# A change to a kernel

A Trainium2 kernel in raw Bass. Each change is traced through the code before it is run; then its result is given, and at the end why.

## The inputs

From the reference program:

~~~python
kernel_name = 'mk_seq_postln_d1_jaxref_r8_44db34'
~~~

The reference program's inputs, by name, type and shape:

~~~text
L0_attn_hidden_states: float32 [2, 1024, 512]
L0_attn_up_w: float32 [128, 512]
L0_attn_gate_w: float32 [128, 512]
L0_attn_local_point: float32 [128]
L0_attn_local_approx_output: float32 [512, 128]
L0_attn_fuse_weight: float32 [512, 128, 6]
L0_attn_discount_factor: float32 [6]
L0_attn_ffn_gate_w: float32 [1248, 512]
L0_attn_ffn_up_w: float32 [1248, 512]
L0_attn_ffn_down_w: float32 [512, 1248]
L0_ffn_c1_w: float32 [16, 512]
L0_ffn_c2_w: float32 [1792, 16]
L0_ffn_w1: float32 [1792, 512]
L0_ffn_w2t: float32 [1792, 512]
~~~

## The kernel

This version passes the check below. Parts that the changes do not touch are left out, as marked.

~~~python
from contextlib import ExitStack, contextmanager
import concourse.bass as bass
from concourse import mybir
F32 = mybir.dt.float32
F16 = mybir.dt.float16
BF16 = mybir.dt.bfloat16
I32 = mybir.dt.int32
U8 = mybir.dt.uint8
ALU = mybir.AluOpType
ACT = mybir.ActivationFunctionType
AX = mybir.AxisListType
P = 128
TOKENS, H, S, G = 2048, 512, 128, 6
# ... lines 14 to 16 left out
GT = 512
GROUPS = TOKENS // GT
TPG = GT // P
# ... lines 20 to 26 left out
PB = PICK_COLS // SPARSITY
# ... lines 28 to 35 left out
TERMS = G + 1
RING = 3
XT_AT = W2_AT
FUSE_AT = XT_AT + 2 * KC * GT
UG_AT = FUSE_AT + (TERMS + 1) * H
TERM_AT = UG_AT + KC * 2 * S
THIRD_XT_AT = TERM_AT + TERMS * GT
assert THIRD_XT_AT + KC * GT <= W1_AT - W1_SLOT
# ... lines 44 to 52 left out
        self.engine, self.sem, self.base, self.n = engine, sem, 0, 0
# ... lines 54 to 66 left out
def program(nc, x, x_t, ug_t, point, discount, fuse_t, w1_all, c1_t, c2_rep, w2_all, consts, out):
    ctx = ExitStack()
    with ctx:
        def sb(name, shape, dt):
            return ctx.enter_context(nc.sbuf_tensor(name, shape, dt))
        def sem(name):
            return ctx.enter_context(nc.semaphore(name))
# ... lines 74 to 76 left out
        xs = sb("xs", [P, GROUPS * 2 * KC * GT], F16)
        work = sb("work", [P, 2 * 3072], F16)
        work32 = work[:, :].bitcast(F32)
# ... lines 80 to 107 left out
        t_exp, t_scale, t_inv, t_in = small[:, 8:12], small[:, 12:16], small[:, 16:20], small[:, 20:24]
        f_part, f_max, f_exp, f_scale, f_inv = small[:, 4:8], small[:, 27:28], small[:, 28:29], small[:, 29:30], small[:, 30:31]
        fuse_scale = small[:, 31:31 + TERMS]
        u_max, d_max, d_two, k_two, factor_max, silu_first = [small[:, i:i + 1] for i in range(38, 44)]
        def words(at, n):
            return big32[:, at:at + n]
        xt = [words(at, KC * GT) for at in (XT_AT, XT_AT + KC * GT, THIRD_XT_AT)]
        fuse_raw = [words(FUSE_AT + (m + 1) * H, H) for m in range(TERMS)]
        ug = words(UG_AT, KC * 2 * S)
        def fuse_part(m, part):
            at = 2 * (FUSE_AT + m * H) + part * H
            return big16[:, at:at + H]
        def term_part(m, part, a=0, n=GT):
            at = 2 * (TERM_AT + m * GT) + part * GT + a
            return big16[:, at:at + n]
        term = [work32[:, i * GT:(i + 1) * GT] for i in range(RING)]
        delta_size = work32[:, RING * GT:(RING + 1) * GT]
        w1_raw = words(W1_AT - W1_SLOT, C1 * W1_SLOT)
        w2_raw = words(W2_AT + W2_SHIFT, C2 * W2_SLOT)
        def w1_part(s, k, part):
            at = 2 * W1_AT + k * 2 * H + part * H
            return lambda a, n: big16[:, bass.ds(s * (2 * W1_SLOT) + (at + a), n)]
        def w2_part(c, k, part):
            at = 2 * W2_AT + k * 2 * H + part * H
            return lambda a, n: big16[:, bass.ds(c * (2 * W2_SLOT) + (at + a), n)]
        def x_part16(g, part, kc, a=0, n=GT):
            return xs[:, bass.ds(g * (2 * KC * GT) + ((part * KC + kc) * GT + a), n)]
# ... lines 135 to 140 stand in the diff
        c1_raw = spare_x(GROUPS - 1, 0, 2 * KC * RANK).bitcast(F32).rearrange("p (k r) -> p k r", k=KC)
        c2_round = spare_x(GROUPS - 1, 2 * KC * P, F2).bitcast(BF16)
        a32 = AUX_AT
        x1_part = [big16[:, 2 * a32 + i * H:2 * a32 + (i + 1) * H] for i in range(2)]
        a16 = 2 * (a32 + H)
        z_sum, z_rest = words(a32 + H, RANK), words(a32 + H + RANK, RANK)
        z_split = big16[:, a16 + 256:a16 + 384].bitcast(BF16)
        z_stack = big16[:, a16 + 512:a16 + 640].bitcast(BF16)
        hit = [big16[:, a16 + 640 + i * PICK_COLS:a16 + 640 + (i + 1) * PICK_COLS] for i in range(2)]
        rank = [big16[:, a16 + 1536 + i * PICK_COLS:a16 + 1536 + (i + 1) * PICK_COLS] for i in range(2)]
        block_max = [words(a32 + H + 1216 + i * 16, PB) for i in range(2)]
        winner = big16[:, a16 + 2496:a16 + 2496 + 2 * P]
        turned = big16[:, a16 + 2752:a16 + 2752 + P]
        assert a16 + 2752 + P <= 2 * W1_AT
        def spread(g, c):
            at = 2 * (W1_AT + 7 * W1_SLOT) + c * GT
            return big16[:, bass.ds((g % 2) * (-8 * W1_SLOT) + at, GT)]
        spread_rows = nc.dram_tensor("spread_rows", [BLOCKS, SPREAD_TILES * P], F16).ap()
        def bank(name):
            return ctx.enter_context(nc.psum_tensor(name, [P, 512], F32))
        pa, pb, pick_a, pick_b = bank("pa"), bank("pb"), bank("pick_a"), bank("pick_b")
        acc = [bank(f"acc{t}") for t in range(TPG)]
        pick_bank = [pick_a, pick_b]
        fuse_in = [sem(f"fuse_in{i}") for i in range(4)]
        vectors_in, const_in, small_in, c2_in = [sem(n) for n in ("vectors_in", "const_in", "small_in", "c2_in")]
        ug_in = [sem(f"ug_in{kc}") for kc in range(KC)]
        xt_in = [[sem(f"xt_in{g}_{kc}") for kc in range(KC)] for g in range(GROUPS)]
        rows_in = [sem(f"rows_in{g}") for g in range(GROUPS)]
        w1_in = [sem("w1_in0"), sem("w1_in1")]
        w2_in = [sem(f"w2_in{i}") for i in range(5)]
        out_done = sem("out_done")
        spread_out = sem("spread_out")
        spread_in = [sem(f"spread_in{g}") for g in range(GROUPS)]
        winner_ready, winner_turned, z_turned = sem("winner_ready"), sem("winner_turned"), sem("z_turned")
        u_ready, delta_pre_ready, taylor_ready = sem("u_ready"), sem("delta_pre_ready"), sem("taylor_ready")
        term_used, delta_sized = sem("term_used"), sem("delta_sized")
        gate_ready, up_ready, down_ready = sem("gate_ready"), sem("up_ready"), sem("down_ready")
        x1_turned, x1t_ready = sem("x1_turned"), sem("x1t_ready")
        z_ready, score_ready = sem("z_ready"), sem("score_ready")
# ... lines 180 to 186 stand in the diff
        x1_hi, c1_hi = sem("x1_hi"), sem("c1_hi")
        gate_scaled = sem("gate_scaled")
        act_lo, peak_ready, term_lo = sem("act_lo"), sem("peak_ready"), sem("term_lo")
        fuse_lo = sem("fuse_lo")
        vstep = sem("vstep")
        delta_ready, terms_ready, banks_added = sem("delta_ready"), sem("terms_ready"), sem("banks_added")
        term_scaled, fuse_scaled, c2_rest = sem("term_scaled"), sem("fuse_scaled"), sem("c2_rest")
        max_part, x_scaled, w_scaled, xlo_ready = sem("max_part"), sem("x_scaled"), sem("w_scaled"), sem("xlo_ready")
        w1_lo, w2_lo, swiglu_ready = sem("w1_lo"), sem("w2_lo"), sem("swiglu_ready")
        x1_ready, x1_lo, score_used = sem("x1_ready"), sem("x1_lo"), sem("score_used")
        z_cut = sem("z_cut")
        c1_scaled, c1_lo = sem("c1_scaled"), sem("c1_lo")
        f_scaled, t_scaled = sem("f_scaled"), sem("t_scaled")
        c2_stacked, masked, rows_out = sem("c2_stacked"), sem("masked"), sem("rows_out")
        W1_BEFORE = 2
        W1_BEFORE_UP = {(0, 0): (2, 3), (0, 1): (3, 4), (1, 0): (4, 5), (1, 1): (5, 6), (2, 0): (6, 7), (2, 1): (7, 8), (3, 0): (9, 10)}
        W1_AFTER_UP = {(2, 1): (8, 9)}
# ... lines 204 to 209 stand in the diff
        FUSE_LOADS = ((0, 2), (2, 4), (4, 6), (6, TERMS))
        def u_bank(g):
            return (pa, pick_a)[g % 2]
        def delta_bank(g):
            return (pb, pick_b)[g % 2]
        def apart(engine, passed):
            engine.sem_inc(passed, 1)
        block = ctx.enter_context(nc.Block())
        @block.sync
        def _(sp):
            def load_first(kc):
                sp.dma_start(ug[:, kc * 2 * S:(kc + 1) * 2 * S], ug_t[:, kc * 2 * S:(kc + 1) * 2 * S]).then_inc(ug_in[kc], 16)
                sp.dma_start(xt[0][:, kc * GT:(kc + 1) * GT], x_t[:, kc, 0:GT]).then_inc(xt_in[0][kc], 16)
            def load_xt(g, pieces=range(KC)):
                for kc in pieces:
                    sp.dma_start(xt[g % 3][:, kc * GT:(kc + 1) * GT], x_t[:, kc, g * GT:(g + 1) * GT]).then_inc(xt_in[g][kc], 16)
            def load_fuse(i):
                m0, m1 = FUSE_LOADS[i]
                sp.dma_start(words(FUSE_AT + (m0 + 1) * H, (m1 - m0) * H), fuse_t[:, m0 * H:m1 * H]).then_inc(fuse_in[i], 16)
            load_first(0)
            load_fuse(0)
# ... lines 231 to 268 left out
            def turn_x1(i):
                g, t = i // TPG, i % TPG
                sp.wait_ge(x1_lo, i + 1)
                for part in range(2):
                    at = (g * 2 + part) * KC * GT
                    dst = xs[:, at:at + KC * GT].rearrange("p (k t) -> p k t", k=KC)[:, :, t * P:(t + 1) * P]
# ... lines 275 to 285 left out
            def load_spread(g, blocks=range(BPC)):
                at = 2 * (W1_AT + 7 * W1_SLOT) - (g % 2) * 8 * W1_SLOT
                sp.wait_ge(spread_out, 16 * TPG * (g + 1))
                dst = big16[:, at:at + C2 * GT].rearrange("p (c t) -> p c t", c=C2)
                src = spread_rows[:, g * TPG * P:(g + 1) * TPG * P].rearrange("(c b) t -> b c t", b=BPC)
                for b in blocks:
                    sp.dma_start(dst[b * SPARSITY:(b + 1) * SPARSITY, :, :],
                                 src[b:b + 1, :, :].broadcast_to([SPARSITY, C2, GT])).then_inc(spread_in[g], 16)
            def store_rows(g):
                sp.wait_ge(rows_out, TPG * (g + 1))
                sp.dma_start(out[g * GT:(g + 1) * GT, :].rearrange("(t p) m -> p t m", p=P),
# ... lines 297 to 331 left out
        def _(pe):
# ... lines 333 to 341 left out
            def second_product(pair, j, weights, first, last, done=None, free=None):
                for t in range(TPG):
# ... lines 344 to 347 left out
                    for ap, wp in ((0, 0), (0, 1), (1, 0)):
                        mm = nc.tensor.matmul(acc[t][:, :], act_part(pair, j, ap, t * P, P), weights(wp)(0, H),
                                              start=(first and ap == wp), stop=(last and ap == 1))
# ... lines 351 to 360 left out
            def group_peaks(g, m):
# ... lines 362 to 366 left out
                elif g == 0 and m == G:
                    peaks(PEAK_X1, [x_part[:, 1:2], c1_part], u_bank(0))
# ... lines 369 to 374 left out
            def up_and_delta(g):
                pe.wait_ge(terms_ready, (g - 1) * G)
                products = ((u_bank(g), 0, u_ready), (delta_bank(g), S, delta_pre_ready))
                for i, (dst, col, done) in enumerate(products if g != 2 else products[::-1]):
# ... lines 379 to 383 left out
                    for kc in range(KC):
                        if i == 0:
                            pe.wait_ge(xt_in[g][kc], 16)
                        mm = nc.tensor.matmul(dst[:, :], ug_v[:, kc, col:col + S], xt[g % 3][:, kc * GT:(kc + 1) * GT],
                                              start=(kc == 0), stop=(kc == KC - 1))
                    mm.then_inc(done, 1)
            def taylor(g):
                for m in range(TERMS):
                    pe.wait_ge(term_lo, g * TERMS + m + 1)
                    if g == 0:
                        pe.wait_ge(fuse_lo, m + 1)
                    for t in range(TPG):
                        if m == 0 and g:
                            pe.wait_ge(sum_copied, (g - 1) * TPG + t + 1)
                        for tp, fp in ((0, 0), (0, 1), (1, 0)):
                            mm = nc.tensor.matmul(acc[t][:, :], term_part(m, tp, t * P, P), fuse_part(m, fp),
                                                  start=(m == 0 and tp == fp), stop=(m == G and tp == 1))
                        if m == G:
                            mm.then_inc(taylor_ready, 1)
                        if g == 0 and m == G and t == 1:
                            group_peaks(0, None)
                    if m < G:
                        mm.then_inc(term_used, 1)
                    group_peaks(g, m)
            def both_products(g, order):
                for part, kc in order:
                    dst, col, done = ((delta_bank(g), S, delta_pre_ready), (u_bank(g), 0, u_ready))[part]
                    if part == 0:
                        if g == 0:
                            pe.wait_ge(ug_in[kc], 16)
                        pe.wait_ge(xt_in[g][kc], 16)
                    mm = nc.tensor.matmul(dst[:, :], ug_v[:, kc, col:col + S], xt[g % 3][:, kc * GT:(kc + 1) * GT],
                                          start=(kc == 0), stop=(kc == KC - 1))
                    if kc == KC - 1:
                        mm.then_inc(done, 1)
# ... lines 419 to 424 stand in the diff
                    both_products(1, [(part, kc) for kc in range(KC) for part in range(2)])
                elif g + 1 < GROUPS:
                    up_and_delta(g + 1)
                taylor(g)
            def z_product(tile, g, t, dst):
                def part(at):
                    if at < KC // 2:
                        return
                    if at == KC // 2:
                        pe.wait_ge(score_used, tile * PICKS + 3)
                        pe.wait_ge(x1t_ready, tile + 2)
                    for kc in range((at - KC // 2) * 2, (at - KC // 2) * 2 + 2):
                        for xp in range(2):
                            n = (2 - xp) * RANK
                            mm = nc.tensor.matmul(dst[:, 0:n], x_part16(g, xp, kc, t * P, P),
                                                  c1_parts[:, kc * 2 * RANK:kc * 2 * RANK + n],
                                                  start=(kc == 0 and xp == 0), stop=(kc == KC - 1 and xp == 1))
                    if at == KC - 1:
                        mm.then_inc(z_ready, 1)
                return part
            def scores(tile, k, dst):
                if k == 0:
# ... lines 447 to 475 left out
            def down(g, u, kind, scored=None):
                before = g * U1 + u - 1
                for j in range(2):
                    m = before * 2 + j
                    slot = (C1 - 1 - j) - (u - 1) * 2 if kind != "last" else 1 - j
                    pe.wait_ge(act_lo, m + 1)
                    first, last = kind == "first" and j == 0, kind == "last" and j == 1
                    second_product(before, j, lambda part: w1_part(slot, 2, part), first, last,
                                   done=down_ready if last else None,
# ... lines 485 to 510 left out
            down(1, 0, "last")
            for g in range(1, GROUPS - 1):
                group1(g)
                unit1(g + 1, 0, g * TPG - 1, (g - 1, TPG - 1))
                down(g + 1, 0, "last", scored=g * TPG - 1)
            group1(GROUPS - 1)
            def second2(g, u, kind, after_first):
                before = g * U2 + u - 1
                for j in range(2):
                    c = (u - 1) * 2 + j if kind != "last" else C2 - 2 + j
                    pe.wait_ge(act_lo, N1 + before * 2 + j + 1)
                    first, last = kind == "first" and j == 0, kind == "last" and j == 1
                    second_product(before + GROUPS * U1, j, lambda part: w2_part(c, 1, part), first, last,
                                   done=sparse_ready if last else None,
# ... lines 525 to 564 left out
            for g in range(2):
# ... lines 566 to 573 left out
                unit2(g + 1, 0, none, none, none, "last")
            for g in (2, 3):
# ... lines 576 to 578 left out
                if g == 2:
                    unit2(3, 0, none, none, none, "last")
            def second_tile(unit, t, done=False):
                for j in range(2):
                    if t == 0:
                        pe.wait_ge(act_lo, N1 + unit * 2 + j + 1)
                    for ap, wp in ((0, 0), (0, 1), (1, 0)):
                        mm = nc.tensor.matmul(acc[t][:, :], act_part(unit + GROUPS * U1, j, ap, t * P, P),
# ... lines 587 to 595 left out
        def _(act):
            act.wait_ge(vectors_in, 16 * 2)
            act.activation(factor, disc_sb[:, :], ACT.Exp, scale=-1.0).then_inc(factor_ready, 1)
            def fuse_high(m):
                if m:
                    act.wait_ge(fuse_lo, m)
                act.activation(fuse_part(m, 0), fuse_raw[m], ACT.Copy, scale=fuse_scale[:, m:m + 1]).then_inc(fuse_hi, 1)
            def x_hi(g, i):
                act.wait_ge(x_scaled, g + 1)
                act.activation(xs[:, bass.ds(g * (2 * KC * GT), KC * GT)], xt[i], ACT.Copy,
                               scale=x_scale[:, bass.ds(g, 1)]).then_inc(xhi_ready, 1)
            def make_delta(g):
                act.wait_ge(delta_pre_ready, g + 1)
                if g == 0:
                    act.wait_ge(point_negated, 1)
                else:
                    act.wait_ge(terms_ready, g * G)
                act.activation(delta_size, delta_bank(g)[:, :], ACT.Abs, bias=point_sb[:, 0:1]).then_inc(delta_sized, 1)
                act.activation(delta_bank(g)[:, :], delta_bank(g)[:, :], ACT.Identity, bias=point_sb[:, 0:1]).then_inc(delta_ready, 1)
            def copy_sums(g, tiles=range(TPG)):
                for t in tiles:
                    act.wait_ge(taylor_ready, g * TPG + t + 1)
                    act.activation(rows[:, g * TPG + t, :], acc[t][:, :], ACT.Copy, scale=t_inv[:, g:g + 1]).then_inc(sum_copied, 1)
            def terms_high(g):
                act.wait_ge(u_ready, g + 1)
# ... lines 621 to 628 stand in the diff
                    else:
                        act.wait_ge(u_copied, g + 1)
                    if g and m < G:
                        act.wait_ge(term_used, (g - 1) * G + m + 1)
                    elif g:
                        act.wait_ge(taylor_ready, g * TPG)
                    act.activation(term_part(m, 0), term[n % RING], ACT.Copy).then_inc(term_hi, 1)
                    if g == 0 and m < G:
                        fuse_high(m + 1)
                    if g == 1 and m == 0:
                        x_hi(0, 0)
                    if g == 2 and m == 2:
                        x_hi(1, 1)
                    if g == 2 and m == 5:
                        act.wait_ge(c2_rest, 1)
                        act.activation(c2_round, c2_raw, ACT.Copy).then_inc(c2_cast, 1)
                    if g == 3 and m == 2:
                        copy_sums(2)
                    if g == 3 and m == 4:
                        act.wait_ge(c2_stacked, 1)
                        x_hi(2, 2)
                    if g == 3 and m == 5:
                        x_hi(3, 0)
            def w1_high(d0, d1):
                for d in range(d0, d1):
                    s = C1 - 1 - d
                    for k in range(3):
                        if d:
                            act.wait_ge(w1_lo, 3 * (d - 1) + k + 1)
                        act.activation(w1_part(s, k, 0)(0, H), w1_raw[:, s * W1_SLOT + k * H:s * W1_SLOT + (k + 1) * H],
                                       ACT.Copy, scale=w_scale[:, 0:1]).then_inc(w1_hi, 1)
            make_delta(0)
            act.wait_ge(fuse_scaled, 1)
            fuse_high(0)
# ... lines 663 to 668 left out
            act.activation(c1_hi_part, c1_raw, ACT.Copy, scale=c1_scale).then_inc(c1_hi, 1)
            act.wait_ge(c2_in, 16)
            act.activation(c2_round, c2_raw, ACT.Copy).then_inc(c2_cast, 1)
# ... lines 672 to 679 left out
            def swiglu(g, u, start=False, tile=None, slots=None):
                pair = g * U1 + u
                for j in range(2):
                    n = g * C1 + u * 2 + j
                    act.wait_ge(gate_ready, n + 1)
                    if not start:
                        act.wait_ge(act_lo, n - 1)
                    apart(act, act_passed)
                    act.activation(act32[j], pa[:, :], ACT.Silu, scale=gate_out[:, bass.ds(g, 1)]).then_inc(silu_ready, 1)
                    if slots is not None:
                        slots(0, j)
                    act.wait_ge(swiglu_ready, n + 1)
                    apart(act, act_passed)
                    act.activation(act_part(pair, j, 0), act32[j], ACT.Copy).then_inc(act_hi, 1)
                    if slots is not None:
                        slots(1, j)
                    if tile is not None and j == 0:
                        x1_high(tile)
            def x1_high(tile):
                act.wait_ge(x1_ready, tile + 1)
                act.wait_ge(x1t_ready, tile + 1)
                apart(act, act_passed)
                act.activation(x1_part[0], rows[:, bass.ds(tile, 1), :].rearrange("p a m -> p (a m)"), ACT.Copy,
                               scale=X1_SCALE).then_inc(x1_hi, 1)
            def w2_high(c0, c1):
                act.wait_ge(w_scaled, 2)
                with act.Fori(c0, c1) as c:
                    for k in range(2):
                        act.wait_ge(w2_lo, c * 2 + (k + 1))
                        apart(act, act_passed)
                        act.activation(w2_part(c, k, 0)(0, H), big32[:, bass.ds(c * W2_SLOT + (W2_AT + W2_SHIFT + k * H), H)],
                                       ACT.Copy, scale=w_scale[:, 1:2]).then_inc(w2_hi, 1)
# ... lines 712 to 725 left out
            for u in range(U1):
                swiglu(0, u, start=(u == 0), slots=prepare(u))
            swiglu(1, 0, slots=lambda at, j: prepare_w2(4 + 2 * j + at))
            act.wait_ge(w2_lo, 2 * C2 + 4)
            with act.Fori(1, GROUPS - 1) as g:
                with act.Fori(1, U1) as u:
                    swiglu(g, u, tile=g * TPG + u - (TPG + 1))
                swiglu(g + 1, 0)
            with act.Fori(1, U1) as u:
                swiglu(GROUPS - 1, u, tile=u + (GROUPS - 1) * TPG - (TPG + 1))
            def hidden(g, u, high=None):
                for j in range(2):
# ... lines 738 to 741 left out
                    act.activation(act_part(GROUPS * U1 + g * U2 + u, j, 0), act32[j], ACT.Relu, scale=HID_SCALE)
                    act.activation(act32[j], act32[j], ACT.Relu, scale=HID_SCALE).then_inc(act_hi, 1)
# ... lines 744 to 757 left out
        def _(pool):
            def low(pair, j, n):
                pool.wait_ge(act_hi, n + 1)
                nc.gpsimd.tensor_tensor(act_part(pair, j, 1), act32[j], act_part(pair, j, 0), ALU.subtract).then_inc(act_lo, 1)
            def terms_low(g):
                for m in range(0 if g else 1, TERMS):
                    n = g * TERMS + m
                    pool.wait_ge(term_hi, n + 1)
                    nc.gpsimd.tensor_tensor(term_part(m, 1), term[n % RING], term_part(m, 0), ALU.subtract).then_inc(term_lo, 1)
            def add_rows(g):
                pool.wait_ge(sum_copied, (g + 1) * TPG)
                pool.dma_start(rows[:, g * TPG:(g + 1) * TPG, :],
                               x[g * GT:(g + 1) * GT, :].rearrange("(t p) m -> p t m", p=P),
# ... lines 771 to 775 left out
            for j in range(2):
                low(0, j, j)
            add_rows(GROUPS - 1)
            with pool.Fori(1, GROUPS * (U1 + U2)) as u:
                for j in range(2):
                    low(u, j, u * 2 + j)
        @block.vector
        def _(dve):
# ... lines 784 to 789 left out
            def power_scales(m, e, s, inv, signal):
# ... lines 791 to 796 left out
                v.tensor_scalar(s, e, -1.0, float((254 + TOP) << 23), ALU.mult, ALU.add).then_inc(signal, 1)
            def take_tile(tile, t, scalar):
                r = rows[:, bass.ds(tile, 1), :].rearrange("p a m -> p (a m)")
                v.scalar_tensor_tensor(out=r, in0=acc[t][:, :], scalar=scalar, in1=r,
                                       op0=ALU.mult, op1=ALU.add).then_inc(banks_added, 1)
# ... lines 802 to 808 left out
            def rest_c2():
                dve.wait_ge(c2_cast, 1)
                v.scalar_tensor_tensor(out=c2_raw, in0=c2_round, scalar=c2_later, in1=c2_raw,
                                       op0=ALU.mult, op1=ALU.add).then_inc(c2_rest, 1)
            def stack_c2():
                dve.wait_ge(c2_cast, 2)
                v.scalar_tensor_tensor(out=c2_stack[:, :], in0=c2_round, scalar=c2_last, in1=c2_raw,
                                       op0=ALU.mult, op1=ALU.add).then_inc(c2_stacked, 1)
# ... lines 817 to 822 left out
            def w1_low(d0, d1):
                for d in range(d0, d1):
                    s = C1 - 1 - d
                    for k in range(3):
                        dve.wait_ge(w1_hi, 3 * d + k + 1)
                        v.scalar_tensor_tensor(out=w1_part(s, k, 1)(0, H), in0=w1_raw[:, s * W1_SLOT + k * H:s * W1_SLOT + (k + 1) * H],
                                               scalar=w_scale[:, 0:1], in1=w1_part(s, k, 0)(0, H),
                                               op0=ALU.mult, op1=ALU.subtract).then_inc(w1_lo, 1)
# ... lines 831 to 833 left out
            def scale_phase1_sums():
# ... lines 835 to 837 left out
                v.tensor_scalar(gate_out, x_inv, w_inv[:, 0:1], None, ALU.mult).then_inc(gate_scaled, 1)
                step(v.tensor_scalar(up_out, x_scale, w_scale[:, 0:1], 2.0 ** -59, ALU.mult, ALU.mult))
                settle()
                dve.wait_ge(gate_scaled, 1)
                step(v.scalar_tensor_tensor(out=spare, in0=gate_out, scalar=2.0 ** 59, in1=gate_out, op0=ALU.mult, op1=ALU.mult))
                settle()
                step(v.tensor_scalar(down_out, spare, w_inv[:, 0:1], None, ALU.mult))
                settle()
            def fuse_max(i):
                m0, m1 = FUSE_LOADS[i]
                dve.wait_ge(fuse_in[i], 16)
                step(v.tensor_reduce(f_part[:, i:i + 1], words(FUSE_AT + (m0 + 1) * H, (m1 - m0) * H), axis=AX.X, op=ALU.max,
                                     apply_absolute_value=True))
# ... lines 851 to 853 left out
            def scale_fuse():
# ... lines 855 to 857 left out
                step(v.scalar_tensor_tensor(out=f_max, in0=factor_max, scalar=1.0, in1=f_max, op0=ALU.max, op1=ALU.mult))
                settle()
                power_scales(f_max, f_exp, f_scale, f_inv, f_scaled)
            def spread_fuse_scale():
                dve.wait_ge(f_scaled, 1)
                step(v.tensor_copy(fuse_scale[:, 0:1], f_scale))
                v.tensor_scalar(fuse_scale[:, 1:TERMS], factor, f_scale, None, ALU.mult).then_inc(fuse_scaled, 1)
            def x_piece(g, kc):
                dve.wait_ge(xt_in[g][kc], 16)
                step(v.tensor_reduce(x_quarter[:, kc:kc + 1], xt[g % 3][:, kc * GT:(kc + 1) * GT], axis=AX.X, op=ALU.max,
# ... lines 868 to 876 left out
            def size_u(g):
                dve.wait_ge(u_ready, g + 1)
                step(v.tensor_reduce(u_max, u_bank(g)[:, :], axis=AX.X, op=ALU.max, apply_absolute_value=True))
# ... lines 880 to 882 left out
            def bound_terms(g):
                settle()
                step(v.tensor_scalar(k_two, d_max, THD, 1.0, ALU.min, ALU.max))
                step(v.tensor_tensor(d_two, d_max, d_max, ALU.mult))
                settle()
                step(v.tensor_tensor(k_two, k_two, k_two, ALU.mult))
                step(v.tensor_tensor(d_two, d_two, d_two, ALU.mult))
                settle()
                step(v.scalar_tensor_tensor(out=d_two, in0=d_two, scalar=1.0, in1=k_two, op0=ALU.max, op1=ALU.mult))
            def bound_sums(g):
                settle()
                v.scalar_tensor_tensor(out=t_part[:, g:g + 1], in0=d_two, scalar=f_inv, in1=u_max, op0=ALU.mult,
                                       op1=ALU.mult).then_inc(max_part, 1)
            def keep_delta(g):
                dve.wait_ge(delta_sized, g + 1)
                step(v.scalar_tensor_tensor(out=u_bank(g)[:, :], in0=delta_size, scalar=THD, in1=delta_bank(g)[:, :],
                                            op0=ALU.is_le, op1=ALU.mult))
            def scale_terms(g):
                if g == 1:
                    peaks(1, 1, delta_bank(0))
                else:
                    peaks(g + 1 if g else 0, 2, delta_bank(g - 1) if g else acc[TPG - 1])
                power_scales(peak[:, 0:1] if g == 1 else peak[:, 1:2], t_exp[:, g:g + 1], t_scale[:, g:g + 1], t_inv[:, g:g + 1], t_scaled)
                dve.wait_ge(t_scaled, g + 1)
# ... lines 907 to 916 stand in the diff
                    else:
# ... lines 918 to 925 stand in the diff
                    v.tensor_tensor(term[n % RING], term[(n - 1) % RING], (u_bank if m >= 5 else delta_bank)(g)[:, :],
                                    ALU.mult).then_inc(terms_ready, 1)
                    if g == 0:
                        fuse_low(m)
                    else:
                        between_terms(g, m)
            def fuse_low(m):
                dve.wait_ge(fuse_hi, m + 1)
                v.scalar_tensor_tensor(out=fuse_part(m, 1), in0=fuse_raw[m], scalar=fuse_scale[:, m:m + 1], in1=fuse_part(m, 0),
                                       op0=ALU.mult, op1=ALU.subtract).then_inc(fuse_lo, 1)
            def between_terms(g, m):
                if g == 1:
                    if m == 2:
                        x_low(0)
                    elif m == 6:
                        w1_max(0)
                        low_c1()
                elif g == 2 and m == 2:
                    rest_c2()
                elif g == 2 and m == 4:
                    w1_max(2)
                elif g == 3 and m == 2:
                    stack_c2()
                elif g == 3 and m in (3, 4, 5):
                    w1_max(m)
            def x_low(g):
                dve.wait_ge(xhi_ready, g + 1)
                lo = xs[:, ((g * 2 + 1) * KC) * GT:((g * 2 + 2) * KC) * GT]
                hi = xs[:, (g * 2 * KC) * GT:((g * 2 + 1) * KC) * GT]
                v.scalar_tensor_tensor(out=lo, in0=xt[g % 3], scalar=x_scale[:, g:g + 1], in1=hi,
                                       op0=ALU.mult, op1=ALU.subtract).then_inc(xlo_ready, 1)
            def scale_c1():
                power_scales(peak[:, 1:2], c1_exp, c1_scale, c1_inv, c1_scaled)
# ... lines 959 to 964 stand in the diff
            fuse_max(1)
            x_piece(0, 2)
            dve.wait_ge(vectors_in, 16 * 2)
            v.tensor_scalar(point_sb[:, 0:1], point_sb[:, 0:1], -1.0, None, ALU.mult).then_inc(point_negated, 1)
# ... lines 969 to 977 stand in the diff
            bound_sums(0)
            spread_fuse_scale()
            x_piece(1, 0)
            scale_terms(0)
            power_scales(peak[:, 0:1], x_exp[:, 0:1], x_scale[:, 0:1], x_inv[:, 0:1], x_scaled)
            fuse_low(0)
            make_terms(0)
            x_piece(1, 1)
            size_u(1)
            size_delta(1)
            bound_terms(1)
            bound_sums(1)
            x_piece(1, 2)
            x_piece(1, 3)
            x_whole(1)
            dve.wait_ge(small_in, 16)
            v.tensor_reduce(c1_part, c1_raw.rearrange("p k r -> p (k r)"), axis=AX.X, op=ALU.max, apply_absolute_value=True).then_inc(max_part, 1)
            scale_terms(1)
            peaks(PEAK_X1, 2, u_bank(0))
            power_scales(peak[:, 0:1], x_exp[:, 1:2], x_scale[:, 1:2], x_inv[:, 1:2], x_scaled)
            scale_c1()
# ... lines 999 to 1019 left out
            def swiglu(g, u, j):
                n = g * C1 + u * 2 + j
                dve.wait_ge(up_ready, n + 1)
                dve.wait_ge(silu_ready, n + 1)
                v.scalar_tensor_tensor(out=act32[j], in0=pb[:, :], scalar=up_out[:, bass.ds(g, 1)], in1=act32[j],
                                       op0=ALU.mult, op1=ALU.mult).then_inc(swiglu_ready, 1)
# ... lines 1026 to 1031 left out
            def moments(g, phase, tiles=range(TPG)):
                for t in tiles:
                    dve.wait_ge(banks_added, added(phase, g, t))
                    apart(dve, vector_passed)
                    step(v.bn_stats(stats[:, t, :], row(g, t)))
                if not tiles:
                    return
                settle()
                apart(dve, vector_passed)
                for t in tiles:
                    step(v.bn_aggr(mv[:, t, :], stats[:, t, :]))
            def normalise(g, signal, tiles=range(TPG), low=None):
                at = slice(tiles[0], tiles[-1] + 1)
                ve_, y_, ya_ = ve[:, at], y[:, at], ya[:, at]
                settle()
                step(v.tensor_scalar(ve_, mv[:, at, 1], EPS, None, ALU.add))
                settle()
                step(v.tensor_scalar(ya_.bitcast(I32), ve_.bitcast(I32), 1, None, ALU.logical_shift_right))
                settle()
                step(v.tensor_scalar(y_.bitcast(I32), ya_.bitcast(I32), -1.0, float(0x5F3759DF), ALU.mult, ALU.add))
                settle()
                def size(factor):
                    step(v.scalar_tensor_tensor(out=ya_, in0=y_, scalar=factor, in1=y_, op0=ALU.mult, op1=ALU.mult))
                    settle()
                    step(v.tensor_tensor(ya_, ya_, ve_, ALU.mult))
                    settle()
                def refine(term):
                    step(v.scalar_tensor_tensor(out=y_, in0=ya_, scalar=term, in1=y_, op0=ALU.add, op1=ALU.mult))
                    settle()
                size(1.0)
                step(v.scalar_tensor_tensor(out=ya_, in0=ya_, scalar=-10.0 / 3.0, in1=ya_, op0=ALU.add, op1=ALU.mult))
                settle()
                refine(5.0)
                size(-0.5 * CUBE ** 3)
                refine(1.5 * CUBE)
                for t in tiles:
                    v.tensor_scalar(row(g, t), row(g, t), mv[:, t, 0:1], y[:, t:t + 1],
                                    ALU.subtract, ALU.mult).then_inc(signal, 1)
                    if t == 1 and low is not None:
                        x1_low(low)
            CUBE = 3.0 / 8.0
            NORM_STEPS = 2 * TPG + 3 + 7
            def x1_low(tile):
                dve.wait_ge(x1_hi, tile + 1)
                v.scalar_tensor_tensor(out=x1_part[1], in0=rows[:, bass.ds(tile, 1), :].rearrange("p a m -> p (a m)"),
                                       scalar=X1_SCALE, in1=x1_part[0], op0=ALU.mult, op1=ALU.subtract).then_inc(x1_lo, 1)
            def cut_z(tile, src):
# ... lines 1079 to 1087 left out
                step(v.tensor_tensor(z_rest, z_sum, z_split[:, 0:RANK], ALU.subtract))
# ... lines 1089 to 1091 left out
                v.tensor_tensor(pieces(6, 2), wide(z_rest, 2), pieces(3, 2), ALU.subtract).then_inc(z_cut, 1)
            Z_STEPS, PICK_STEPS = 4, 3
            def pick(tile, k, src):
# ... lines 1095 to 1104 left out
                step(v.tensor_tensor(r, h, rev_wide[:, :].rearrange("p (b j) -> p b j", j=SPARSITY), ALU.mult))
                settle()
                last = v.tensor_reduce(winner[:, bass.ds((tile % 2) * P + k * PB, PB)], r, axis=AX.X, op=ALU.max)
                if k == PICKS - 1:
                    last.then_inc(winner_ready, 1)
                else:
                    step(last)
            def w2_low(c0, c1):
                dve.wait_ge(w_scaled, 2)
                with dve.Fori(c0, c1) as c:
                    for k in range(2):
                        dve.wait_ge(w2_hi, c * 2 + (k + 1))
                        v.scalar_tensor_tensor(out=w2_part(c, k, 1)(0, H), in0=big32[:, bass.ds(c * W2_SLOT + (W2_AT + W2_SHIFT + k * H), H)],
                                               scalar=w_scale[:, 1:2], in1=w2_part(c, k, 0)(0, H),
                                               op0=ALU.mult, op1=ALU.subtract).then_inc(w2_lo, 1)
# ... lines 1120 to 1127 left out
            def scale_phase2():
# ... lines 1129 to 1132 left out
                step(v.scalar_tensor_tensor(out=hid_out, in0=w_inv[:, 1:2], scalar=2.0 ** 8, in1=w_inv[:, 1:2],
                                            op0=ALU.mult, op1=ALU.mult))
            for u in range(U1):
                for j in range(2):
# ... lines 1137 to 1140 left out
                    swiglu(0, u, j)
# ... lines 1142 to 1155 left out
                    elif (u, j) == (3, 1):
                        w2_max(3)
                        w2_max(4)
                        w2_peak()
                    if u == U1 - 1:
                        w2_low(W2_PLAN[2 * j + 1], W2_PLAN[2 * j + 2])
            for j in range(2):
                w2_low(W2_PLAN[4 + 2 * j], W2_PLAN[5 + 2 * j])
                swiglu(1, 0, j)
                w2_low(W2_PLAN[5 + 2 * j], W2_PLAN[6 + 2 * j])
            dve.wait_ge(w2_lo, 2 * C2 + 4)
            step(v.tensor_scalar(winner.rearrange("p (a c) -> p a c", a=2), ident32.unsqueeze(1).broadcast_to([P, 2, P]),
                                 0.0, None, ALU.mult))
            def unit1(g, u, tile, nxt=None):
                cut_z(tile, pick_a)
                swiglu(g, u, 0)
                if nxt is not None:
                    x1_low(nxt)
                pick(tile, 0, pick_a)
                pick(tile, 1, pick_b)
                pick(tile, 2, pick_a)
                swiglu(g, u, 1)
# ... lines 1178 to 1187 stand in the diff
                    pick(last, 3, pick_b)
            def tile_units1(g):
                with steps.loop(2, U1, TILE_STEPS) as u:
                    unit1(g, u, (g - 1) * TPG + (u - 2), (g - 1) * TPG + (u - 1))
            dve.wait_ge(w2_lo, 2 * C2 + 4)
# ... lines 1193 to 1199 stand in the diff
                take(g, down_ready, down_out[:, bass.ds(g, 1)])
                first_unit1(g + 1, g * TPG - 1)
            tile_units1(GROUPS - 1)
            def mask_hidden(g, u):
                if isinstance(u, int) and u == 0:
                    dve.wait_ge(spread_in[g], 16 * BPC)
                for j in range(2):
                    n = g * C2 + u * 2 + j
                    dve.wait_ge(hid_ready, n + 1)
                    dve.wait_ge(act_lo, N1 + n - 1)
                    apart(dve, vector_passed)
                    v.scalar_tensor_tensor(out=act32[j], in0=spread(g, u * 2 + j), scalar=own_rank, in1=(pa, pb)[j][:, :],
                                           op0=ALU.is_equal, op1=ALU.mult).then_inc(masked, 1)
            tile = (GROUPS - 1) * TPG - 1
            settle()
            cut_z(tile, pick_a)
            mask_hidden(0, 0)
            pick(tile, 0, pick_a)
            pick(tile, 1, pick_b)
            take(GROUPS - 1, down_ready, down_out[:, GROUPS - 1:GROUPS])
            pick(tile, 2, pick_a)
            def first_unit(g, tile, phase, signal, low=None):
# ... lines 1222 to 1225 left out
                moments((g - 1) % GROUPS, phase)
                normalise((g - 1) % GROUPS, signal, low=low)
            for g in range(2):
                first_unit(g, g * 2 + ((GROUPS - 1) * TPG - 1), (1, 2)[g], (x1_ready, rows_out)[g], g * 2 + (GROUPS - 1) * TPG)
# ... lines 1230 to 1251 left out
            for t in range(TPG):
                take(3, sparse_ready, hid_out, [t])
                moments(3, 2, [t])
            normalise(3, rows_out)
# ... lines 1256 to 1268 left out
def kernel(L0_attn_hidden_states, L0_attn_up_w, L0_attn_gate_w, L0_attn_local_point, L0_attn_local_approx_output,
# ... lines 1270 to 1276 left out
    X = a(L0_attn_hidden_states).reshape(TOKENS, H)
# ... lines 1278 to 1309 left out
~~~

## The check

Each version is built for the chip and then run in the instruction-level simulator with its race detector on. The run must end, and the outputs must be finite and agree with the reference within bounds. A version can fail by a data race, a semaphore race, a deadlock, NaN or inf, wrong values, a read of memory that it has not written, or a refusal by the build. The simulator fills memory that was never written with NaN and refuses most reads of bytes that still belong to an earlier tile.

## Change 1, to the kernel above

~~~diff
--- before.py
+++ after.py
@@ -135,6 +135,7 @@
         act32 = [work32[:, j * GT:(j + 1) * GT] for j in range(2)]
         def act_part(pair, j, part, a=0, n=GT):
             return work[:, bass.ds((pair % 2) * (4 * GT) + (4 * GT + (2 * j + part) * GT + a), n)]
+        warm = work[:, 8 * GT:9 * GT]
         def spare_x(g, a, n):
             return xs[:, g * 2 * KC * GT + a:g * 2 * KC * GT + a + n]
         c2_raw = spare_x(GROUPS - 2, 0, 2 * F2).bitcast(F32)
@@ -180,7 +181,7 @@
         hid_ready, sparse_ready = sem("hid_ready"), sem("sparse_ready")
         factor_ready, fuse_hi, u_copied, xhi_ready = sem("factor_ready"), sem("fuse_hi"), sem("u_copied"), sem("xhi_ready")
         term_hi, c2_cast = sem("term_hi"), sem("c2_cast")
-        point_negated = sem("point_negated")
+        point_negated, warm_ready = sem("point_negated"), sem("warm_ready")
         sum_copied = sem("sum_copied")
         silu_ready, act_hi = sem("silu_ready"), sem("act_hi")
         w1_hi, w2_hi = sem("w1_hi"), sem("w2_hi")
@@ -204,6 +205,7 @@
         W2_PIECES = ((2, 5), (5, 8), (8, 12), (0, 2), (12, C2))
         W2_PLAN = (0, 1, 3, 4, 8, 9, 11, 13, C2)
         N1 = GROUPS * C1
+        WARM = 8
         def added(phase, g, t):
             return TPG * (1 + GROUPS * phase) + TPG * g + (t + 1)
         act_passed, vector_passed, tensor_passed = sem("act_passed"), sem("vector_passed"), sem("tensor_passed")
@@ -419,6 +421,9 @@
                     if g == 1 and part == 1 and kc == 1:
                         pe.wait_ge(delta_ready, 1)
                         peaks(0, [x_part[:, 0:1], t_part[:, 0:1]], acc[TPG - 1])
+            pe.wait_ge(warm_ready, 1)
+            for _ in range(WARM):
+                nc.tensor.matmul(acc[0][:, :], warm[:, 0:P], warm, start=True, stop=True)
             both_products(0, ((0, 0), (1, 0), (0, 1), (1, 1), (0, 2), (0, 3), (1, 2), (1, 3)))
             for g in range(GROUPS):
                 if g == 0:
@@ -621,8 +626,11 @@
                 act.wait_ge(term_scaled, g + 1)
                 if g:
                     act.wait_ge(term_lo, g * TERMS + 1 - RING)
+                if g == 0:
+                    act.activation(term_part(0, 0), u_bank(0)[:, :], ACT.Copy, scale=t_in[:, 0:1]).then_inc(term_hi, 1)
+                    fuse_high(1)
                 act.activation(term[g * TERMS % RING], u_bank(g)[:, :], ACT.Copy, scale=t_in[:, g:g + 1]).then_inc(u_copied, 1)
-                for m in range(TERMS):
+                for m in range(0 if g else 1, TERMS):
                     n = g * TERMS + m
                     if m:
                         act.wait_ge(terms_ready, g * G + m)
@@ -907,10 +915,13 @@
                 v.tensor_tensor(t_in[:, g:g + 1], t_scale[:, g:g + 1], f_inv, ALU.mult).then_inc(term_scaled, 1)
             def first_term_low():
                 dve.wait_ge(term_hi, 1)
-                v.tensor_tensor(term_part(0, 1), term[0], term_part(0, 0), ALU.subtract).then_inc(term_lo, 1)
+                v.scalar_tensor_tensor(out=term_part(0, 1), in0=u_bank(0)[:, :], scalar=t_in[:, 0:1], in1=term_part(0, 0),
+                                       op0=ALU.mult, op1=ALU.subtract).then_inc(term_lo, 1)
             def make_terms(g):
                 for m in range(1, TERMS):
                     n = g * TERMS + m
+                    if n == 1:
+                        first_term_low()
                     if m == 1:
                         dve.wait_ge(u_copied, g + 1)
                         dve.wait_ge(delta_ready, g + 1)
@@ -918,8 +929,6 @@
                         dve.wait_ge(terms_ready, g * G + m - 1)
                     if n >= RING:
                         dve.wait_ge(term_lo, n + 1 - RING)
-                    if n == 1:
-                        first_term_low()
                     if m == 5:
                         keep_delta(g)
                         settle()
@@ -959,6 +968,7 @@
             def low_c1():
                 dve.wait_ge(c1_hi, 1)
                 v.scalar_tensor_tensor(out=c1_lo_part, in0=c1_raw, scalar=c1_scale, in1=c1_hi_part, op0=ALU.mult, op1=ALU.subtract).then_inc(c1_lo, 1)
+            v.memset(warm, 0.0).then_inc(warm_ready, 1)
             x_piece(0, 0)
             fuse_max(0)
             x_piece(0, 1)
@@ -969,9 +979,9 @@
             size_factor()
             x_piece(0, 3)
             x_whole(0)
+            fuse_max(2)
             size_delta(0)
             bound_terms(0)
-            fuse_max(2)
             size_u(0)
             fuse_max(3)
             scale_fuse()
@@ -1178,10 +1188,17 @@
                 if nxt is not None:
                     pick(tile, 3, pick_b)
             TILE_STEPS = Z_STEPS + PICKS * PICK_STEPS - 1
-            def first_unit1(g, last=None, ahead=range(TPG), behind=()):
-                moments(g - 1, 1, ahead)
+            def first_unit1(g, last=None, halves=False):
+                if halves:
+                    swiglu(g, 1, 0)
+                    moments(g - 1, 1, (0, 1))
+                    normalise(g - 1, x1_ready, (0, 1), low=g * TPG - TPG)
+                    swiglu(g, 1, 1)
+                    moments(g - 1, 1, (2, 3))
+                    normalise(g - 1, x1_ready, (2, 3))
+                    return
+                moments(g - 1, 1)
                 swiglu(g, 1, 0)
-                moments(g - 1, 1, behind)
                 normalise(g - 1, x1_ready, low=g * TPG - TPG)
                 swiglu(g, 1, 1)
                 if last is not None:
@@ -1193,7 +1210,7 @@
             for g in range(GROUPS):
                 dve.wait_ge(rows_in[g], 16)
             take(0, down_ready, down_out[:, 0:1])
-            first_unit1(1, ahead=(), behind=range(TPG))
+            first_unit1(1, halves=True)
             with steps.loop(1, GROUPS - 1, NORM_STEPS + TPG * TILE_STEPS) as g:
                 tile_units1(g)
                 unit1(g + 1, 0, g * TPG - 1)
~~~

### Trace

1. The diff in order.
   - `warm = work[:, 8 * GT:9 * GT]`, a new F16 name on `work`.
   - New semaphore `warm_ready`, and `WARM = 8`.
   - PE: a wait on `warm_ready`, then eight matmuls into `acc[0]`.
   - ACT `terms_high(0)`: `term_part(0, 0)` comes straight from `u_bank(0)`, then `fuse_high(1)`, then the copy to `term[0]`; the loop starts at m=1.
   - DVE `first_term_low`: reads `u_bank(0)` and `t_in`, and moves ahead of the `u_copied` wait.
   - DVE: a memset of `warm`; `fuse_max(2)` moves before `size_delta(0)`.
   - `first_unit1`: a `halves` form for g=1, two tiles at a time.

2. `warm` bytes. `work` has 6144 F16 columns and `warm` is 4096..4607, or fp32 words 2048..2303. `term` takes words 0..1535 and `delta_size` 1536..2047. `act_part` for pair 0 is F16 2048..4095, and for pair 1 j=0 part 0 it is 4096..4607, the same bytes as `warm`. That pair is written after ACT has waited on `gate_ready`, which PE raises after the warm matmuls in program order, and the Trainium skill's TensorE page states that matmuls complete in program order. The printed lines leave no overlap. Lines 80 to 107 are left out; no printed name borrows these columns.

3. Warm matmuls. `v.memset(warm, 0.0).then_inc(warm_ready, 1)` writes all 512 columns on 128 partitions, and PE waits for 1. Stationary is [128,128] F16, moving [128,512] F16, output one fp32 bank: legal. Only one increment of `warm_ready` exists. `acc[0]` is next written by `taylor(0)` with `start=(m == 0 and tp == fp)`. For tp=0, fp=0 that clears the bits and overwrites, so no residue survives, and the residue is zero anyway.

4. `terms_high(0)` counts. ACT waits `u_ready` 1 and `term_scaled` 1, writes `term_part(0,0)` and makes `term_hi` 1. `fuse_high(1)` waits `fuse_lo` 1, raised by DVE `fuse_low(0)`, which stands before `make_terms(0)` and needs only `fuse_hi` 1 from the earlier `fuse_high(0)`. Then `u_copied` becomes 1. Loop m=1 waits `terms_ready` 1, raises `term_hi` to 2 and calls `fuse_high(2)`; m=5 calls `fuse_high(6)`; m=6 calls none. Each of `fuse_high(0..6)` runs once, and `term_hi` reaches 7. For g=1 the range starts at 0 and nothing differs.

5. Could DVE and ACT wait on each other? DVE: `fuse_low(0)`, wait `term_hi` 1, first low product, wait `u_copied` 1. ACT reaches `term_hi` 1 without `term_lo`, and reaches `u_copied` with `fuse_lo` 1 only. The chain runs forward; no cycle.

6. `first_term_low` reads `t_in` as a pointer scalar written by DVE. The Trainium skill's VectorE page warns that a same-engine read after write is stale without a semaphore. Here `dve.wait_ge(term_hi, 1)` follows ACT's `term_scaled` wait, which is raised by the `t_in` write, so that read is covered transitively. Both low and high derive from u·t_in in fp32, as `term[0]` did, so values hold. It has one PSUM tensor input, `in1` and the output in SBUF: legal.

7. `term_lo` is raised first by DVE and then by Pool. Can Pool's first increment arrive before DVE's? Pool n=1 waits `term_hi` 2, which needs `terms_ready` 1, raised by a DVE instruction issued behind the low product on a strict FIFO queue. The order holds as it did.

8. Reuse of pa, which is `u_bank(0)`. `keep_delta(0)` writes it at m=5: ACT's read is closed by the `u_copied` wait, DVE's by the `term_lo` waits from n=3 on. PE's next write is `peaks(PEAK_X1, ..., u_bank(0))` at m=G, after `term_lo` 7. Both closed.

9. Can ACT and DVE be in pa together? After `term_hi` 1, DVE reads pa for the low product while ACT runs `fuse_high(1)` and then reads pa for `term[0]`. No semaphore separates the two reads. By the cycle formulas, DVE takes (120+512)/0.96, about 658 ns, and the ACT spacer about (224+512)/1.2, 613 ns, so they may overlap slightly. The Trainium skill's PSUM page counts two engines reading one bank and quadrant as a collision. Both accesses are reads; neither changes a byte, so an ordering check on data has no write to pair. This stays the open risk, depending on whether the check counts read against read.

10. `fuse_max(2)` moved. It writes `f_part[:, 2:3]`, disjoint from `d_max`, and reads words loaded under `fuse_in[2]`. `size_u(0)` already stood behind it. `size_delta` needs nothing from it. `scale_fuse` still follows `fuse_max(3)`. SP lines 231 to 268 are left out, so it cannot be shown whether that load waits on something DVE now does later.

11. `first_unit1(1, halves=True)`. `swiglu(1,1,0)` comes first, as before, since the old `ahead=()` returned early. `moments(0,1,(0,1))` waits `banks_added` 21 and 22; four steps. `normalise` uses slices 0:2 and raises `x1_ready` to 1 and 2; at t=1 `x1_low(0)` waits `x1_hi` 1. ACT, in group 1 unit 1 j=0, calls `x1_high(0)` with `x1_ready` 1 after `swiglu_ready`, already raised, so this ends. `swiglu(1,1,1)` follows; ACT's Silu j=1 is behind `x1_high(0)`. Then tiles 2 and 3 use slices 2:4, `t == 1` never holds, and `x1_ready` reaches 4. ACT's later `x1_high(1..3)` find their counts.

12. Step counting. The halves run outside `steps.loop`, so `step` counts the extra ten in Python. In the loop body `moments` and `normalise` still have 8 + 3 + 7 steps, equal to `NORM_STEPS`, with `moments(g - 1, 1)` over all four tiles. `apart` gains one `vector_passed` increment; no printed line waits on that semaphore.

13. Weighing. Counts, values and reuse close. The riskiest new access is the DVE read of `u_bank(0)`: its data is closed by `dve.wait_ge(term_hi, 1)` and the later write by the `term_lo` waits, while the read beside ACT's read remains unordered. With no write in that pair, the expected outcome is a clean run; a bank conflict is the alternative.

Verdict before the run: it passes the check (chance of passing: 66 in 100).

### Result

The version failed with a data race.

~~~text
PsumBankConflict: PSUM bank conflict (core 0): Activation READ(pa) and the earlier DVE READ(pa) both use PSUM bank 0, partitions 0-31, and nothing orders them: the earlier instruction is DVE instruction #41 and engine Activation is only synchronized with DVE instructions through #40.
Prior Instruction I-5768 : DVE TensorScalarPtr wait:S[term_hi]>=1 out=[dt.float16@big_set+18944:[[63488, 128], [1, 512]]] in=[dt.float32@pa_set:[[512, 128], [1, 512]], dt.float32@small_set+20:[[44, 128], [1, 1]], dt.float16@big_set+18432:[[63488, 128], [1, 512]]] op0=AluOpType.mult reverse0=False op1=AluOpType.subtract reverse1=False apply_transpose=False is_tensor_scalar_addr=False is_scalar_tensor_tensor=True is_tensor_tensor_scan=False negate_second_output=False  update:S[term_lo]++1
Current Instruction I-4491 : ACT Activation out=[dt.float32@work_set:[[3072, 128], [1, 512]]] in=[dt.float32@pa_set:[[512, 128], [1, 512]], 0, dt.float32@small_set+20:[[44, 128], [1, 1]], 0] func=ActivationFunctionType.Copy  update:S[u_copied]++1
~~~

## Trying a fix

Step 9 found it: DVE #41, I-5768, is the `first_term_low` read of `pa`; ACT's I-4491, raising `u_copied`, is synchronized only through #40. Read against read counts. ACT must wait for `term_lo` 1 before that copy, which keeps the early high part and low product.

~~~diff
--- before.py
+++ after.py
@@ -630,4 +630,5 @@
                     act.activation(term_part(0, 0), u_bank(0)[:, :], ACT.Copy, scale=t_in[:, 0:1]).then_inc(term_hi, 1)
                     fuse_high(1)
+                    act.wait_ge(term_lo, 1)
                 act.activation(term[g * TERMS % RING], u_bank(g)[:, :], ACT.Copy, scale=t_in[:, g:g + 1]).then_inc(u_copied, 1)
                 for m in range(0 if g else 1, TERMS):
~~~

`term_lo` 1 comes from the low product itself, so its read of `pa` ends before ACT's copy. DVE needs only `term_hi` 1 and its own earlier work for it, so no cycle forms. Pool's first increment waits for `term_hi` 2, behind the new ACT wait, so the count is unambiguous. The remaining risk is a fault hidden behind this one: `warm` against a left-out buffer, the moved `fuse_max(2)`, or the halves form. Chance of passing: 84 in 100.

The patched version passed the check.

The pass confirms that ACT's second read of `pa` was the unordered one, and it rules out a second fault in what the check covers; the patched version was not run on a chip. The patch cures the fault: `term_lo` 1 marks the end of DVE's read. It gives up the overlap of that low product with the copy to `term[0]` and keeps the early high part. No printed line shows another such pair.

## Why change 1 failed

The rule that decides the case is on the PSUM page of the Trainium skill: two engines may not use one PSUM bank and quadrant at once, even when both only read. Before the change, only ACT read `u_bank(0)` at this point, and `first_term_low` took its input from `term[0]` in SBUF. DVE's earlier read of the bank in `size_u(0)` stands before the `t_in` write whose `term_scaled` ACT waits for, so the printed lines had no unordered pair of reads there.

On a chip the results could be wrong. The PSUM page reports ScalarE-read with VectorE-read on one bank and quadrant raising `PSUM_COLLISION`, with mostly wrong data. By the cycle formulas of the VectorE page the two reads may overlap slightly; this was not measured.

The trace in hindsight. Step 9 reached the exact pair and wrote "No semaphore separates the two reads", then discounted it with "neither changes a byte, so an ordering check on data has no write to pair", though it kept the pair as the open risk. That leaned on a checker that looks only for changed data. The check's rules were not needed to doubt it: the PSUM page cited in the same step counts reads against reads as a collision. Step 13 repeated the assumption and forecast a pass.

The printed code showed the gap by counting: the only DVE increment ACT waits on between its two `pa` reads is `fuse_lo` 1, raised before the low product. Step 8 set the reads of `pa` only against its later writes, which it closed correctly, and so did not pair the two reads with each other. Step 5 was right that no cycle exists, but the freedom it found, ACT reaching `u_copied` without `term_lo`, is what left the reads unordered. The patched version takes that freedom away and still has no cycle, because DVE raises `term_lo` 1 on `term_hi` 1, which ACT has already raised.

The other counts hold: `banks_added` 21 and 22, ten `normalise` steps, and `NORM_STEPS` of 18.

To carry over. When a change makes a second engine access a PSUM tile, for example by reading it directly instead of its SBUF copy, pair the accesses that different engines among ScalarE, VectorE and TensorE make to the same bank and 32-partition quadrant, reads against reads included. For each pair, name the semaphore wait, or the chain of waits, that orders them.
